# First version of a fused attention, gated-FFN and double layer-norm kernel in raw Bass: five engine programs, hand-placed semaphores, shared PSUM banks and overlaid SBUF phases

A Trainium2 kernel in raw Bass, reviewed for correctness before it was run.

## The reference

~~~python
import numpy as np
import jax
import jax.numpy as jnp
def _softmax(x, axis=-1):
    return jax.nn.softmax(x, axis=axis)
def _gelu(x):
    return jax.nn.gelu(x, approximate=True)
def _silu(x):
    return jax.nn.silu(x)
def _sigmoid(x):
    return jax.nn.sigmoid(x)
def _layernorm(x, axis=-1, eps=1e-05):
    m = jnp.mean(x, axis=axis, keepdims=True)
    v = jnp.var(x, axis=axis, keepdims=True)
    return (x - m) / jnp.sqrt(v + eps)
def _scatter_add(tgt, idx, src, axis=0):
    return tgt.at[idx].add(src)
def _segment_sum(src, seg, n):
    return jax.ops.segment_sum(src, seg, n)
kernel_name = 'mk_seq_postln_d1_jaxref_r8_e421c1'
def setup_inputs(seed: int=0):
    np.random.seed(seed)
    _w = jnp.asarray
    def _L0_attn_setup():
        import jax, jax.numpy as jnp
        import numpy as np
        NEG_INF = -1e+30
        def rotary_pos_emb(x):
            B, T, H, D = x.shape
            exponents = (jnp.arange(0, D, 2)[:D // 2] // D).astype(jnp.float32)
            freqs = 1.0 / jnp.power(jnp.float32(1000.0), exponents)
            theta = jnp.arange(T, dtype=jnp.float32)[:, None] * freqs[None, :]
            cos = jnp.cos(theta)[None, :, None, :]
            sin = jnp.sin(theta)[None, :, None, :]
            xr = x.astype(jnp.float32).reshape(B, T, H, D // 2, 2)
            x0, x1 = (xr[..., 0], xr[..., 1])
            out = jnp.stack([x0 * cos - x1 * sin, x0 * sin + x1 * cos], axis=-1)
            return out.reshape(B, T, H, D).astype(x.dtype)
        def attention_fwd(x, wq, wk, wv, wo, n_heads=32):
            B, T, C = x.shape
            hd = C // n_heads
            xq = (x @ wq.T).reshape(B, T, n_heads, hd)
            xk = (x @ wk.T).reshape(B, T, n_heads, hd)
            xv = (x @ wv.T).reshape(B, T, n_heads, hd)
            xq = rotary_pos_emb(xq)
            xk = rotary_pos_emb(xk)
            scale = hd ** (-0.5)
            scores = jnp.einsum('bqhd,bkhd->bhqk', xq, xk) * scale
            causal = jnp.tril(jnp.ones((T, T), dtype=bool))
            scores = jnp.where(causal[None, None], scores, NEG_INF)
            probs = jax.nn.softmax(scores.astype(jnp.float32), axis=-1).astype(xq.dtype)
            out = jnp.einsum('bhqk,bkhd->bqhd', probs, xv).reshape(B, T, C)
            return out @ wo.T
        key = jax.random.key(seed)
        ks = jax.random.split(key, 5)
        B, T, C = (2, 256, 512)
        s = 0.02
        return {'x': jax.random.normal(ks[0], (B, T, C), jnp.float32), 'wq': jax.random.normal(ks[1], (C, C), jnp.float32) * s, 'wk': jax.random.normal(ks[2], (C, C), jnp.float32) * s, 'wv': jax.random.normal(ks[3], (C, C), jnp.float32) * s, 'wo': jax.random.normal(ks[4], (C, C), jnp.float32) * s}
    _L0_attn_in = _L0_attn_setup()
    def _L0_ffn_setup():
        import jax, jax.numpy as jnp
        import numpy as np
        HIDDEN = 512
        INTER = 1376
        def _ternary_quantize(w):
            scale = jnp.mean(jnp.abs(w))
            return jnp.clip(jnp.round(w / scale), -1.0, 1.0) * scale
        key = jax.random.key(seed)
        kx, kg, ku, kd = jax.random.split(key, 4)
        x = jax.random.normal(kx, (2, 256, HIDDEN), dtype=jnp.float32)
        w_gate = _ternary_quantize(jax.random.normal(kg, (INTER, HIDDEN), dtype=jnp.float32) * 0.02)
        w_up = _ternary_quantize(jax.random.normal(ku, (INTER, HIDDEN), dtype=jnp.float32) * 0.02)
        w_down = _ternary_quantize(jax.random.normal(kd, (HIDDEN, INTER), dtype=jnp.float32) * 0.02)
        return {'x': x, 'w_gate': w_gate, 'w_up': w_up, 'w_down': w_down}
    _L0_ffn_in = _L0_ffn_setup()
    _d = {'L0_attn_x': _L0_attn_in['x'], 'L0_attn_wq': _L0_attn_in['wq'], 'L0_attn_wk': _L0_attn_in['wk'], 'L0_attn_wv': _L0_attn_in['wv'], 'L0_attn_wo': _L0_attn_in['wo'], 'L0_ffn_w_gate': _L0_ffn_in['w_gate'], 'L0_ffn_w_up': _L0_ffn_in['w_up'], 'L0_ffn_w_down': _L0_ffn_in['w_down']}
    _x0 = _d['L0_attn_x']
    _d['L0_attn_x'] = jax.random.normal(jax.random.fold_in(jax.random.key(seed), 1), (4, 256, 512), dtype=_x0.dtype)
    del _x0
    return _d
def reference(L0_attn_x, L0_attn_wq, L0_attn_wk, L0_attn_wv, L0_attn_wo, L0_ffn_w_gate, L0_ffn_w_up, L0_ffn_w_down):
    def _L0_attn_ref(x, wq, wk, wv, wo):
        import jax, jax.numpy as jnp
        import numpy as np
        NEG_INF = -1e+30
        def rotary_pos_emb(x):
            B, T, H, D = x.shape
            exponents = (jnp.arange(0, D, 2)[:D // 2] // D).astype(jnp.float32)
            freqs = 1.0 / jnp.power(jnp.float32(1000.0), exponents)
            theta = jnp.arange(T, dtype=jnp.float32)[:, None] * freqs[None, :]
            cos = jnp.cos(theta)[None, :, None, :]
            sin = jnp.sin(theta)[None, :, None, :]
            xr = x.astype(jnp.float32).reshape(B, T, H, D // 2, 2)
            x0, x1 = (xr[..., 0], xr[..., 1])
            out = jnp.stack([x0 * cos - x1 * sin, x0 * sin + x1 * cos], axis=-1)
            return out.reshape(B, T, H, D).astype(x.dtype)
        def attention_fwd(x, wq, wk, wv, wo, n_heads=32):
            B, T, C = x.shape
            hd = C // n_heads
            xq = (x @ wq.T).reshape(B, T, n_heads, hd)
            xk = (x @ wk.T).reshape(B, T, n_heads, hd)
            xv = (x @ wv.T).reshape(B, T, n_heads, hd)
            xq = rotary_pos_emb(xq)
            xk = rotary_pos_emb(xk)
            scale = hd ** (-0.5)
            scores = jnp.einsum('bqhd,bkhd->bhqk', xq, xk) * scale
            causal = jnp.tril(jnp.ones((T, T), dtype=bool))
            scores = jnp.where(causal[None, None], scores, NEG_INF)
            probs = jax.nn.softmax(scores.astype(jnp.float32), axis=-1).astype(xq.dtype)
            out = jnp.einsum('bhqk,bkhd->bqhd', probs, xv).reshape(B, T, C)
            return out @ wo.T
        return attention_fwd(x, wq, wk, wv, wo)
    def _L0_ffn_ref(x, w_gate, w_up, w_down):
        import jax, jax.numpy as jnp
        import numpy as np
        HIDDEN = 512
        INTER = 1376
        def _ternary_quantize(w):
            scale = jnp.mean(jnp.abs(w))
            return jnp.clip(jnp.round(w / scale), -1.0, 1.0) * scale
        xf = x.astype(jnp.float32) / 128.0
        gate = jnp.einsum('bsh,ih->bsi', xf, w_gate)
        up = jnp.einsum('bsh,ih->bsi', xf, w_up)
        inter = jax.nn.silu(gate) * up
        inter_q = jnp.trunc(jnp.clip(inter * 128.0, -128.0, 127.0)).astype(jnp.int8)
        down = jnp.einsum('bsi,hi->bsh', inter_q.astype(jnp.float32), w_down)
        out = jnp.trunc(jnp.clip(down * 128.0, -128.0, 127.0)).astype(jnp.int8)
        return out
    x = L0_attn_x
    x = _layernorm(x + _L0_attn_ref(x, L0_attn_wq, L0_attn_wk, L0_attn_wv, L0_attn_wo), axis=-1)
    x = _layernorm(x + _L0_ffn_ref(x, L0_ffn_w_gate, L0_ffn_w_up, L0_ffn_w_down), axis=-1)
    return x
_drawn_inputs = setup_inputs
def setup_inputs(seed=0):
    import zlib
    import numpy as np
    out = dict(_drawn_inputs(seed))
    spreads = {}
    factors = {'L0_attn_wq': 8.0, 'L0_attn_wk': 7.902}
    for name, (base, spread) in spreads.items():
        noise = np.random.default_rng([zlib.crc32(name.encode()), seed]).standard_normal(out[name].shape)
        drawn = base * np.exp(spread * noise) if base else spread * noise
        out[name] = jnp.asarray(drawn.astype(out[name].dtype))
    for name, factor in factors.items():
        out[name] = (out[name] * factor).astype(out[name].dtype)
    return out
~~~

## The kernel

A first version; none has passed the check yet.

The kernel computes a whole post-norm transformer layer for four sequences in one launch. Most large float32 products are split into a high and a low float32r part, so that three fast matmuls stand in for one exact product. Attention runs head by head through a software pipeline over PE, DVE and ACT. It gets its softmax denominator from a column of ones in V. The FFN then reuses the attention buffers and PSUM banks, emulates the int8 truncation with the add-a-magic-number rounding, and normalises the result.

~~~python
import concourse.bass as bass
from concourse import mybir
from contextlib import ExitStack
F32 = mybir.dt.float32
F32R = mybir.dt.float32r
ALU = mybir.AluOpType
ACT = mybir.ActivationFunctionType
P = 128
B, T, C, H, D = 4, 256, 512, 32, 16
INTER = 1376
NI = -(-INTER // P)
NT = T // P
NTT = B * NT
NC = C // P
NBLK = H // 2
NG = H // 4
SLOT = 64
KROWS = 3 * D
SW = 3 * P
BIG = 1.0e30
HUGE = 3.0e38
MAGIC = 1.5 * 2.0 ** 23
EPS = 1e-5
HALF = 512
NHALF = B * T // HALF
K_ID = 0
K_MASK = K_ID + P
K_ROT = K_MASK + 2 * P
K_HALF = K_ROT + 4 * NT
NK = K_HALF + 1
R_A, R_S, R_PT, R_QKT, R_SM, R_P, R_PTS = 2, 3, 2, 3, 3, 3, 3
LAG_PT, LAG_AV = 3, 5
A_USES = ["dve"] * 4 + ["act"] * 2 + ["act"] * NG + ["dve"] * NT
V_USE, AV_USE, Y_USE = 4, 6, 6 + NG
def layer(nc, xT, x, wqkvo, wgu, wd, consts, out):
    ctx = ExitStack()
    with ctx:
        def sb(name, shape, dt, where=ctx):
            return where.enter_context(nc.sbuf_tensor(name, shape, dt))
        K = sb("K", [P, NK], F32)
        ident = K[:, K_ID:K_ID + P]
        mask = K[:, K_MASK:K_MASK + 2 * P]
        Y = sb("Y", [P, NTT * C], F32)
        gu_raw = sb("gu_raw", [P, 2, 2 * NC * P], F32)
        wd_raw = sb("wd_raw", [P, 2, C], F32)
        mv = sb("mv", [P, NT, 8], F32)
        st = sb("st", [P, NT, 6], F32)
        ph1 = ctx.enter_context(ExitStack())
        WH = sb("WH", [P, 4, NC, C], F32R, ph1)
        WL = sb("WL", [P, 4, NC, C], F32R, ph1)
        QS = sb("QS", [P, 2, NT, NBLK * P], F32, ph1)
        w_raw = QS[:, :, :, :].rearrange("p a t (c n) -> p (a t) c n", c=NC)
        XR = sb("XR", [P, NC, T], F32, ph1)
        XH = sb("XH", [P, NC, T], F32R, ph1)
        XL = sb("XL", [P, NC, T], F32R, ph1)
        XN = sb("XN", [P, NT, C], F32, ph1)
        T1 = sb("T1", [P, 2, C], F32, ph1)
        RQ = sb("RQ", [P, 2, C], F32, ph1)
        V = sb("V", [P, NT, H, 32], F32, ph1)
        QKT = sb("QKT", [P, R_QKT, 2, T], F32R, ph1)
        SM = sb("SM", [P, R_SM, SW], F32, ph1)
        PR = sb("PR", [P, R_P, SW], F32, ph1)
        PTS = sb("PTS", [P, R_PTS, SW], F32, ph1)
        nb = sb("nb", [P, H, NT], F32, ph1)
        OT = sb("OT", [P, NG, T], F32, ph1)
        rden = sb("rden", [P, 4, H // 2], F32, ph1)
        ON = sb("ON", [P, NT, C], F32, ph1)
        OH = sb("OH", [P, NC, T], F32R, ph1)
        OL = sb("OL", [P, NC, T], F32R, ph1)
        RES = sb("RES", [P, NT, C], F32, ph1)
        ph1.close()
        YH = sb("YH", [P, NC, B * T], F32R)
        YL = sb("YL", [P, NC, B * T], F32R)
        GH = sb("GH", [P, 2, 2 * NC * P], F32R)
        GL = sb("GL", [P, 2, 2 * NC * P], F32R)
        DH = sb("DH", [P, NI, C], F32R)
        DL = sb("DL", [P, NI, C], F32R)
        IQ = sb("IQ", [P, NI * B * T], F32R)
        f_sil = sb("f_sil", [P, 2, HALF], F32)
        f_v = sb("f_v", [P, HALF], F32)
        f_c = sb("f_c", [P, HALF], F32)
        f_r = sb("f_r", [P, HALF], F32)
        f_d = sb("f_d", [P, HALF], F32)
        f_s = sb("f_s", [P, HALF], F32)
        f_e = sb("f_e", [P, HALF], F32)
        z = sb("z", [P, 2, C], F32)
        o = sb("o", [P, 2, C], F32)
        mz = sb("mz", [P, 2, 8], F32)
        sz = sb("sz", [P, 2, 6], F32)
        bank = [ctx.enter_context(nc.psum_tensor(f"bank{i}", [P, 512], F32)) for i in range(8)]
        bA, bTR, bS, bPT = bank[0:2], bank[2], bank[3:6], bank[6:8]
        bYT, bG, bU, bD = bank[0:2], bank[2:4], bank[4:6], bank[6:8]
        names = """k_in w_in w_hi w_lo v_init xt_in xn_in xh xl proj t1 rope stack v_sb tr qkt sc sm pr pt pts pv ot
                   ob on oT oh ol yp res ln_dve ln_var ln_rstd y_out
                   yt yh yl gu_in wd_in gu_hi gu_lo wd_hi wd_lo g_mm u_mm sil f_dve f_r_ready f_sgn iq
                   dn d_sb o_dve o_r o_sgn z_var z_rstd z_out stored""".split()
        S = {n: ctx.enter_context(nc.semaphore("s_" + n)) for n in names}
        block = ctx.enter_context(nc.Block())
        per = {e: A_USES.count(e) for e in ("dve", "act")}
        def a_reader(k):
            if k < V_USE:
                return "rope", k + 1, 4
            if k < AV_USE:
                return "v_sb", k - V_USE + 1, 2
            if k < Y_USE:
                return "ot", k - AV_USE + 1, NG
            return "res", k - Y_USE + 1, NT
        def heads_schedule():
            return range(H + LAG_AV)
        @block.sync
        def _(sp):
            sp.dma_start(K[:, :], consts).then_inc(S["k_in"], 16)
            with sp.Fori(0, B) as b:
                sp.wait_ge(S["xl"], b)
                sp.dma_start(XR[:, :, :], xT[bass.ds(b, 1)].rearrange("o (c p) t -> p (o c) t", p=P)).then_inc(S["xt_in"], 16)
                sp.wait_ge(S["res"], b * NT)
                sp.dma_start(XN[:, :, :], x[bass.ds(b, 1)].rearrange("o (t p) c -> p (o t) c", p=P)).then_inc(S["xn_in"], 16)
            def weights(i, slot, first):
                if not first:
                    sp.wait_ge(S["gu_lo"], i - 1)
                    sp.wait_ge(S["wd_lo"], i - 1)
                sp.dma_start(gu_raw[:, slot, :], wgu[bass.ds(i, 1)].rearrange("o p n -> p (o n)")).then_inc(S["gu_in"], 16)
                sp.dma_start(wd_raw[:, slot, :], wd[bass.ds(i, 1)].rearrange("o p n -> p (o n)")).then_inc(S["wd_in"], 16)
            weights(0, 0, True)
            weights(1, 1, True)
            with sp.Fori(2, NI - 1, 2) as i:
                weights(i, 0, False)
                weights(i + 1, 1, False)
            weights(NI - 1, 0, False)
            for t in range(NTT):
                sp.wait_ge(S["z_out"], t + 1)
                sp.dma_start(out[t * P:(t + 1) * P, :], o[:, t % 2, :]).then_inc(S["stored"], 16)
            sp.wait_ge(S["stored"], 16 * NTT)
        @block.gpsimd
        def _(pool):
            for w in range(4):
                pool.dma_start(w_raw[:, w, :, :], wqkvo[w].rearrange("(c p) n -> p c n", p=P)).then_inc(S["w_in"], 16)
            with pool.Fori(0, B) as b:
                pool.wait_ge(S["xh"], b + 1)
                nc.gpsimd.tensor_tensor(XL[:, :, :], XR[:, :, :], XH[:, :, :].bitcast(F32), ALU.subtract).then_inc(S["xl"], 1)
                for n in range(4):
                    a, t = divmod(n, NT)
                    pool.wait_ge(S["rope"], b * 4 + n + 1)
                    pool.wait_ge(S["tr"], b * NBLK)
                    pool.wait_ge(S["w_lo"], 4)
                    q = RQ[:, n % 2, :].rearrange("p (h d) -> p h d", d=D)
                    s = QS[:, a, t, :].rearrange("p (h k d) -> p h k d", k=4, d=D)
                    for k in (0, 1 if a == 0 else 2):
                        last = nc.gpsimd.tensor_copy(s[:, :, k, :].bitcast(F32R), q)
                    last.then_inc(S["stack"], 1)
                    pool.wait_ge(S["stack"], b * 8 + 2 * n + 1)
                    nc.gpsimd.tensor_tensor(s[:, :, 2 if a == 0 else 1, :], q, s[:, :, 0, :], ALU.subtract).then_inc(S["stack"], 1)
                for t in range(NT):
                    pool.wait_ge(S["ln_var"], b * NT + t + 1)
                    nc.gpsimd.tensor_tensor(mv[:, t, 3:4], mv[:, t, 2:3], K[:, K_HALF:K_HALF + 1], ALU.pow).then_inc(S["ln_rstd"], 1)
            pool.wait_ge(S["y_out"], NTT)
            def split(i, slot, first):
                pool.wait_ge(S["gu_hi"], i + 1)
                if not first:
                    pool.wait_ge(S["u_mm"], NHALF * (i - 1))
                nc.gpsimd.tensor_tensor(GL[:, slot, :], gu_raw[:, slot, :], GH[:, slot, :].bitcast(F32), ALU.subtract).then_inc(S["gu_lo"], 1)
                pool.wait_ge(S["wd_hi"], i + 1)
                at = bass.ds(i, 1)
                nc.gpsimd.tensor_tensor(DL[:, at, :].rearrange("p o n -> p (o n)"), wd_raw[:, slot, :],
                                        DH[:, at, :].rearrange("p o n -> p (o n)").bitcast(F32), ALU.subtract).then_inc(S["wd_lo"], 1)
            split(0, 0, True)
            split(1, 1, True)
            with pool.Fori(2, NI - 1, 2) as i:
                split(i, 0, False)
                split(i + 1, 1, False)
            split(NI - 1, 0, False)
            for t in range(NTT):
                pool.wait_ge(S["z_var"], t + 1)
                nc.gpsimd.tensor_tensor(mz[:, t % 2, 3:4], mz[:, t % 2, 2:3], K[:, K_HALF:K_HALF + 1], ALU.pow).then_inc(S["z_rstd"], 1)
        @block.scalar
        def _(act):
            for w in range(4):
                act.wait_ge(S["w_in"], 16 * (w + 1))
                nc.scalar.activation(WH[:, w, :, :], w_raw[:, w, :, :], ACT.Copy).then_inc(S["w_hi"], 1)
            act.wait_ge(S["k_in"], 16)
            with act.Fori(0, B) as b:
                act.wait_ge(S["xt_in"], b * 16 + 16)
                act.wait_ge(S["proj"], b * 6)
                nc.scalar.activation(XH[:, :, :], XR[:, :, :], ACT.Copy).then_inc(S["xh"], 1)
                for n in range(4):
                    a, t = divmod(n, NT)
                    act.wait_ge(S["proj"], b * 6 + n + 1)
                    act.wait_ge(S["rope"], b * 4 + max(n - 1, 0))
                    sin = K[:, K_ROT + 4 * t + 2 * a + 1:K_ROT + 4 * t + 2 * a + 2]
                    nc.scalar.activation(T1[:, n % 2, :], bA[n % 2][:, :], ACT.Copy, scale=sin).then_inc(S["t1"], 1)
                for t in range(NT):
                    act.wait_ge(S["proj"], b * 6 + 4 + t + 1)
                    act.wait_ge(S["v_init"], 2)
                    nc.scalar.activation(V[:, t, :, 0:D], bA[(V_USE + t) % 2][:, :].rearrange("p (h d) -> p h d", d=D),
                                         ACT.Copy).then_inc(S["v_sb"], 1)
                def qkt(j):
                    act.wait_ge(S["tr"], b * NBLK + j + 1)
                    act.wait_ge(S["sc"], b * H + max(2 * (j - R_QKT + 1), 0))
                    nc.scalar.activation(QKT[:, j % R_QKT, :, :], bTR[:, :].rearrange("p (a t) -> p a t", a=2),
                                         ACT.Copy).then_inc(S["qkt"], 1)
                def exps(h):
                    act.wait_ge(S["sm"], b * H + h + 1)
                    act.wait_ge(S["pt"], b * H + max(h - R_P + 1, 0))
                    for t in range(NT):
                        cols = slice(0, P) if t == 0 else slice(P, SW)
                        last = nc.scalar.activation(PR[:, h % R_P, cols], SM[:, h % R_SM, cols], ACT.Exp,
                                                    bias=nb[:, h, t:t + 1], scale=-1.0)
                    last.then_inc(S["pr"], 1)
                def ot(g):
                    act.wait_ge(S["pv"], b * H + 4 * (g + 1))
                    nc.scalar.activation(OT[:, g, :], bA[(AV_USE + g) % 2][:, 0:T], ACT.Copy).then_inc(S["ot"], 1)
                qkt(0)
                qkt(1)
                for s in heads_schedule():
                    if s % 2 == 0 and s // 2 + 2 < NBLK:
                        qkt(s // 2 + 2)
                    if s < H:
                        exps(s)
                    if s >= LAG_AV + 3 and (s - LAG_AV) % 4 == 3:
                        ot((s - LAG_AV) // 4)
                for k in range(2):
                    act.wait_ge(S["oT"], b * 2 + k + 1)
                    act.wait_ge(S["yp"], b * NT)
                    nc.scalar.activation(OH[:, 2 * k:2 * k + 2, :], bPT[k][:, :].rearrange("p (c t) -> p c t", c=2),
                                         ACT.Copy).then_inc(S["oh"], 1)
            act.wait_ge(S["y_out"], NTT)
            for t in range(NTT):
                act.wait_ge(S["yt"], t + 1)
                nc.scalar.activation(YH[:, :, t * P:(t + 1) * P], bYT[t % 2][:, :].rearrange("p (c t) -> p c t", c=NC),
                                     ACT.Copy).then_inc(S["yh"], 1)
            def split(i, slot, first):
                act.wait_ge(S["gu_in"], 16 * i + 16)
                if not first:
                    act.wait_ge(S["u_mm"], NHALF * (i - 1))
                nc.scalar.activation(GH[:, slot, :], gu_raw[:, slot, :], ACT.Copy).then_inc(S["gu_hi"], 1)
                act.wait_ge(S["wd_in"], 16 * i + 16)
                at = bass.ds(i, 1)
                nc.scalar.activation(DH[:, at, :].rearrange("p o n -> p (o n)"), wd_raw[:, slot, :], ACT.Copy).then_inc(S["wd_hi"], 1)
            def gate(i, half):
                act.wait_ge(S["g_mm"], NHALF * i + half + 1)
                nc.scalar.activation(f_sil[:, half, :], bG[half][:, :], ACT.Silu, scale=1.0 / 128).then_inc(S["sil"], 1)
                act.wait_ge(S["f_r_ready"], NHALF * i + half + 1)
                nc.scalar.activation(f_s[:, :], f_r[:, :], ACT.Sign).then_inc(S["f_sgn"], 1)
            split(0, 0, True)
            split(1, 1, True)
            with act.Fori(0, NI - 3, 2) as i:
                for u in range(2):
                    for half in range(NHALF):
                        gate(i + u, half)
                    split(i + u + 2, u, False)
            for half in range(NHALF):
                gate(NI - 3, half)
            split(NI - 1, 0, False)
            for i in (NI - 2, NI - 1):
                for half in range(NHALF):
                    gate(i, half)
            for t in range(NTT):
                act.wait_ge(S["dn"], t + 1)
                nc.scalar.activation(f_sil[:, t % 2, :], bD[t % 2][:, :], ACT.Copy, scale=128.0).then_inc(S["d_sb"], 1)
                act.wait_ge(S["o_r"], t + 1)
                nc.scalar.activation(f_s[:, :], f_r[:, :], ACT.Sign).then_inc(S["o_sgn"], 1)
        @block.vector
        def _(dve):
            nc.vector.memset(V[:, :, :, :], 0.0).then_inc(S["v_init"], 1)
            dve.wait_ge(S["v_init"], 1)
            nc.vector.memset(V[:, :, :, D:D + 1], 1.0).then_inc(S["v_init"], 1)
            for w in range(4):
                dve.wait_ge(S["w_hi"], w + 1)
                nc.vector.tensor_tensor(WL[:, w, :, :], w_raw[:, w, :, :], WH[:, w, :, :].bitcast(F32), ALU.subtract).then_inc(S["w_lo"], 1)
            dve.wait_ge(S["w_lo"], 4)
            nc.vector.memset(QS[:, :, :, :].rearrange("p a t (h k) -> p (a t h) k", k=SLOT)[:, :, KROWS:SLOT], 0.0).then_inc(S["v_init"], 1)
            dve.wait_ge(S["k_in"], 16)
            with dve.Fori(0, B) as b:
                for n in range(4):
                    a, t = divmod(n, NT)
                    dve.wait_ge(S["t1"], b * 4 + n + 1)
                    dve.wait_ge(S["stack"], b * 8 + 2 * max(n - 1, 0))
                    cos = K[:, K_ROT + 4 * t + 2 * a:K_ROT + 4 * t + 2 * a + 1]
                    src = bA[n % 2][:, :].rearrange("p (h e d) -> p h e d", e=2, d=D // 2)
                    sn = T1[:, n % 2, :].rearrange("p (h e d) -> p h e d", e=2, d=D // 2)
                    dst = RQ[:, n % 2, :].rearrange("p (h e d) -> p h e d", e=2, d=D // 2)
                    nc.vector.scalar_tensor_tensor(out=dst[:, :, 0, :], in0=src[:, :, 0, :], scalar=cos, in1=sn[:, :, 1, :],
                                                   op0=ALU.mult, op1=ALU.subtract)
                    nc.vector.scalar_tensor_tensor(out=dst[:, :, 1, :], in0=src[:, :, 1, :], scalar=cos, in1=sn[:, :, 0, :],
                                                   op0=ALU.mult, op1=ALU.add).then_inc(S["rope"], 1)
                def scores(h):
                    dve.wait_ge(S["sc"], b * H + h + 1)
                    dve.wait_ge(S["pr"], b * H + max(h - R_SM + 1, 0))
                    dve.wait_ge(S["k_in"], 16)
                    for t in range(NT):
                        cols = slice(0, P) if t == 0 else slice(P, SW)
                        m = mask[:, P:2 * P] if t == 0 else mask
                        last = nc.vector.tensor_tensor_reduce(out=SM[:, h % R_SM, cols], in0=bS[h % R_S][:, cols], in1=m, scale=1.0,
                                                              scalar=HUGE, op0=ALU.add, op1=ALU.min, accum_out=nb[:, h, t:t + 1])
                    last.then_inc(S["sm"], 1)
                def pts(h):
                    dve.wait_ge(S["pt"], b * H + h + 1)
                    dve.wait_ge(S["pv"], b * H + max(h - R_PTS + 1, 0))
                    nc.vector.tensor_copy(PTS[:, h % R_PTS, :], bPT[h % R_PT][:, 0:SW]).then_inc(S["pts"], 1)
                for s in heads_schedule():
                    if s < H:
                        scores(s)
                    if LAG_PT <= s < H + LAG_PT:
                        pts(s - LAG_PT)
                for u in range(4):
                    half, t = divmod(u, NT)
                    dve.wait_ge(S["ob"], b * 4 + u + 1)
                    src = bS[(H + u) % R_S][:, :].rearrange("p (h d) -> p h d", d=32)
                    nc.vector.reciprocal(rden[:, u, :].rearrange("p (h o) -> p h o", o=1), src[:, :, D:D + 1]).then_inc(S["on"], 1)
                    dve.wait_ge(S["on"], b * 8 + 2 * u + 1)
                    nc.vector.tensor_tensor(ON[:, t, half * (C // 2):(half + 1) * (C // 2)].rearrange("p (h d) -> p h d", d=D),
                                            src[:, :, 0:D], rden[:, u, :].rearrange("p (h o) -> p h o", o=1).broadcast_to((P, H // 2, D)),
                                            ALU.mult).then_inc(S["on"], 1)
                for k in range(2):
                    dve.wait_ge(S["oh"], b * 2 + k + 1)
                    nc.vector.tensor_tensor(OL[:, 2 * k:2 * k + 2, :], bPT[k][:, :].rearrange("p (c t) -> p c t", c=2),
                                            OH[:, 2 * k:2 * k + 2, :].bitcast(F32), ALU.subtract).then_inc(S["ol"], 1)
                dve.wait_ge(S["xn_in"], b * 16 + 16)
                for t in range(NT):
                    dve.wait_ge(S["yp"], b * NT + t + 1)
                    nc.vector.tensor_tensor(RES[:, t, :], bA[(Y_USE + t) % 2][:, :], XN[:, t, :], ALU.add).then_inc(S["res"], 1)
                    dve.wait_ge(S["res"], b * NT + t + 1)
                    nc.vector.bn_stats(st[:, t, :], RES[:, t, :]).then_inc(S["ln_dve"], 1)
                    dve.wait_ge(S["ln_dve"], b * 2 * NT + 2 * t + 1)
                    dve.wait_ge(S["k_in"], 16)
                    nc.vector.bn_aggr(mv[:, t, 0:2], st[:, t, :]).then_inc(S["ln_dve"], 1)
                    dve.wait_ge(S["ln_dve"], b * 2 * NT + 2 * t + 2)
                    nc.vector.tensor_scalar(mv[:, t, 2:3], mv[:, t, 1:2], EPS, None, ALU.add).then_inc(S["ln_var"], 1)
                for t in range(NT):
                    dve.wait_ge(S["ln_rstd"], b * NT + t + 1)
                    nc.vector.tensor_scalar(Y[:, bass.ds(b * (NT * C) + t * C, C)], RES[:, t, :], mv[:, t, 0:1], mv[:, t, 3:4],
                                            ALU.subtract, ALU.mult).then_inc(S["y_out"], 1)
            for t in range(NTT):
                dve.wait_ge(S["yh"], t + 1)
                nc.vector.tensor_tensor(YL[:, :, t * P:(t + 1) * P], bYT[t % 2][:, :].rearrange("p (c t) -> p c t", c=NC),
                                        YH[:, :, t * P:(t + 1) * P].bitcast(F32), ALU.subtract).then_inc(S["yl"], 1)
            def truncate(n, ready, sgn, sgn_value, chain, base, dst, v):
                k = [base]
                def link(ins):
                    ins.then_inc(chain, 1)
                    k[0] += 1
                    dve.wait_ge(chain, k[0])
                link(nc.vector.tensor_scalar(f_c[:, :], v, -128.0, 127.0, ALU.max, ALU.min))
                nc.vector.tensor_scalar(f_r[:, :], f_c[:, :], MAGIC, -MAGIC, ALU.add, ALU.add).then_inc(ready, 1)
                dve.wait_ge(ready, sgn_value)
                link(nc.vector.tensor_tensor(f_d[:, :], f_r[:, :], f_c[:, :], ALU.subtract))
                link(nc.vector.tensor_tensor(f_e[:, :], f_d[:, :], f_r[:, :], ALU.mult))
                dve.wait_ge(sgn, sgn_value)
                link(nc.vector.scalar_tensor_tensor(out=f_d[:, :], in0=f_e[:, :], scalar=0.0, in1=f_s[:, :], op0=ALU.is_gt, op1=ALU.mult))
                return nc.vector.tensor_tensor(dst, f_r[:, :], f_d[:, :], ALU.subtract)
            def inner(i, half):
                n = NHALF * i + half
                dve.wait_ge(S["sil"], n + 1)
                dve.wait_ge(S["u_mm"], n + 1)
                nc.vector.tensor_tensor(f_v[:, :], f_sil[:, half, :], bU[half][:, :], ALU.mult).then_inc(S["f_dve"], 1)
                dve.wait_ge(S["f_dve"], n * 5 + 1)
                at = i * (B * T) + half * HALF
                dst = IQ[:, bass.ds(at, HALF)]
                truncate(n, S["f_r_ready"], S["f_sgn"], n + 1, S["f_dve"], n * 5 + 1, dst, f_v[:, :]).then_inc(S["iq"], 1)
            with dve.Fori(0, NI - 1, 2) as i:
                for u in range(2):
                    for half in range(NHALF):
                        inner(i + u, half)
            for half in range(NHALF):
                inner(NI - 1, half)
            for t in range(NTT):
                dve.wait_ge(S["d_sb"], t + 1)
                base = t * 8
                r = t % 2
                truncate(t, S["o_r"], S["o_sgn"], t + 1, S["o_dve"], base, f_v[:, :], f_sil[:, r, :]).then_inc(S["o_dve"], 1)
                dve.wait_ge(S["o_dve"], base + 5)
                nc.vector.tensor_tensor(z[:, r, :], f_v[:, :], Y[:, t * C:(t + 1) * C], ALU.add).then_inc(S["o_dve"], 1)
                dve.wait_ge(S["o_dve"], base + 6)
                nc.vector.bn_stats(sz[:, r, :], z[:, r, :]).then_inc(S["o_dve"], 1)
                dve.wait_ge(S["o_dve"], base + 7)
                nc.vector.bn_aggr(mz[:, r, 0:2], sz[:, r, :]).then_inc(S["o_dve"], 1)
                dve.wait_ge(S["o_dve"], base + 8)
                nc.vector.tensor_scalar(mz[:, r, 2:3], mz[:, r, 1:2], EPS, None, ALU.add).then_inc(S["z_var"], 1)
                dve.wait_ge(S["z_rstd"], t + 1)
                if t >= 2:
                    dve.wait_ge(S["stored"], 16 * (t - 1))
                nc.vector.tensor_scalar(o[:, r, :], z[:, r, :], mz[:, r, 0:1], mz[:, r, 3:4], ALU.subtract, ALU.mult).then_inc(S["z_out"], 1)
        @block.tensor
        def _(pe):
            def three(dst, ah, al, bh, bl, n):
                for c in range(n):
                    nc.tensor.matmul(dst, ah(c), bh(c), start=(c == 0), stop=False)
                    nc.tensor.matmul(dst, ah(c), bl(c), start=False, stop=False)
                    last = nc.tensor.matmul(dst, al(c), bh(c), start=False, stop=(c == n - 1))
                return last
            pe.wait_ge(S["k_in"], 16)
            pe.wait_ge(S["v_init"], 3)
            with pe.Fori(0, B) as b:
                def a_free(k):
                    if k >= R_A:
                        name, count, per_b = a_reader(k - R_A)
                        pe.wait_ge(S[name], b * per_b + count)
                    else:
                        pe.wait_ge(S["res"], b * NT)
                pe.wait_ge(S["xh"], b + 1)
                pe.wait_ge(S["xl"], b + 1)
                for n in range(6):
                    w, t = divmod(n, NT)
                    a_free(n)
                    pe.wait_ge(S["w_lo"], w + 1)
                    tok = slice(t * P, (t + 1) * P)
                    three(bA[n % 2][:, :], lambda c: XH[:, c, tok], lambda c: XL[:, c, tok],
                          lambda c: WH[:, w, c, :], lambda c: WL[:, w, c, :], NC).then_inc(S["proj"], 1)
                def stack_t(j):
                    if j == 0:
                        pe.wait_ge(S["stack"], b * 8 + 8)
                    pe.wait_ge(S["qkt"], b * NBLK + j)
                    for a in range(2):
                        for t in range(NT):
                            last = nc.tensor.transpose(bTR[:, a * T + t * P:a * T + (t + 1) * P], QS[:, a, t, j * P:(j + 1) * P], ident)
                    last.then_inc(S["tr"], 1)
                def scores(h):
                    j, half = divmod(h, 2)
                    rows = slice(half * SLOT, half * SLOT + KROWS)
                    pe.wait_ge(S["qkt"], b * NBLK + j + 1)
                    pe.wait_ge(S["sm"], b * H + max(h - R_S + 1, 0))
                    if h < R_S:
                        pe.wait_ge(S["on"], b * 8)
                    q = QKT[rows, j % R_QKT, 0, :]
                    k = QKT[rows, j % R_QKT, 1, :]
                    nc.tensor.matmul(bS[h % R_S][:, 0:P], q[:, 0:P], k[:, 0:P], start=True, stop=True)
                    nc.tensor.matmul(bS[h % R_S][:, P:SW], q[:, P:T], k[:, 0:T], start=True, stop=True).then_inc(S["sc"], 1)
                def probs_t(h):
                    pe.wait_ge(S["pr"], b * H + h + 1)
                    pe.wait_ge(S["pts"], b * H + max(h - R_PT + 1, 0))
                    if h < R_PT:
                        pe.wait_ge(S["ol"], b * 2)
                    for i in range(3):
                        last = nc.tensor.transpose(bPT[h % R_PT][:, i * P:(i + 1) * P], PR[:, h % R_P, i * P:(i + 1) * P], ident)
                    last.then_inc(S["pt"], 1)
                def pv(h):
                    g, r = divmod(h, 4)
                    if r == 0:
                        a_free(AV_USE + g)
                    pe.wait_ge(S["pts"], b * H + h + 1)
                    if h == 0:
                        pe.wait_ge(S["v_sb"], b * 2 + 2)
                    dst = bA[(AV_USE + g) % 2][32 * r:32 * r + 32, 0:T]
                    p = PTS[:, h % R_PTS, :]
                    nc.tensor.matmul(dst, V[:, 0, h, :], p[:, 0:T], start=True, stop=False)
                    nc.tensor.matmul(dst[:, P:T], V[:, 1, h, :], p[:, T:SW], start=False, stop=True).then_inc(S["pv"], 1)
                stack_t(0)
                stack_t(1)
                for s in heads_schedule():
                    if s % 2 == 0 and s // 2 + 2 < NBLK:
                        stack_t(s // 2 + 2)
                    if s < H:
                        scores(s)
                    if LAG_PT <= s < H + LAG_PT:
                        probs_t(s - LAG_PT)
                    if s >= LAG_AV:
                        pv(s - LAG_AV)
                for u in range(4):
                    half, t = divmod(u, NT)
                    pe.wait_ge(S["ot"], b * NG + (half + 1) * (NG // 2))
                    pe.wait_ge(S["sm"], b * H + H)
                    if u >= R_S:
                        pe.wait_ge(S["on"], b * 8 + 2 * (u - R_S + 1))
                    for g in range(NG // 2):
                        last = nc.tensor.transpose(bS[(H + u) % R_S][:, g * P:(g + 1) * P],
                                                   OT[:, half * (NG // 2) + g, t * P:(t + 1) * P], ident)
                    last.then_inc(S["ob"], 1)
                for k in range(2):
                    pe.wait_ge(S["on"], b * 8 + 4 * (k + 1))
                    pe.wait_ge(S["pts"], b * H + H)
                    for i in range(2):
                        for t in range(NT):
                            c = 2 * k + i
                            last = nc.tensor.transpose(bPT[k][:, i * T + t * P:i * T + (t + 1) * P], ON[:, t, c * P:(c + 1) * P], ident)
                    last.then_inc(S["oT"], 1)
                pe.wait_ge(S["ol"], b * 2 + 2)
                for t in range(NT):
                    a_free(Y_USE + t)
                    tok = slice(t * P, (t + 1) * P)
                    three(bA[(Y_USE + t) % 2][:, :], lambda c: OH[:, c, tok], lambda c: OL[:, c, tok],
                          lambda c: WH[:, 3, c, :], lambda c: WL[:, 3, c, :], NC).then_inc(S["yp"], 1)
            for t in range(NTT):
                pe.wait_ge(S["y_out"], t + 1)
                if t >= 2:
                    pe.wait_ge(S["yl"], t - 1)
                for c in range(NC):
                    last = nc.tensor.transpose(bYT[t % 2][:, c * P:(c + 1) * P], Y[:, t * C + c * P:t * C + (c + 1) * P], ident)
                last.then_inc(S["yt"], 1)
            def up(i, slot, first):
                pe.wait_ge(S["gu_lo"], i + 1)
                for half in range(NHALF):
                    n = NHALF * i + half
                    tok = slice(half * HALF, (half + 1) * HALF)
                    if first:
                        pe.wait_ge(S["yl"], (half + 1) * NTT // NHALF)
                    for k, (dst, done, read) in enumerate(((bG, "g_mm", "sil"), (bU, "u_mm", "f_r_ready"))):
                        if not first:
                            pe.wait_ge(S[read], n - 1)
                        w = [m[:, slot, :].rearrange("p (k c n) -> p k c n", k=2, c=NC) for m in (GH, GL)]
                        three(dst[half][:, :], lambda c: w[0][:, k, c, :], lambda c: w[1][:, k, c, :],
                              lambda c: YH[:, c, tok], lambda c: YL[:, c, tok], NC).then_inc(S[done], 1)
            up(0, 0, True)
            up(1, 1, False)
            with pe.Fori(2, NI - 1, 2) as i:
                up(i, 0, False)
                up(i + 1, 1, False)
            up(NI - 1, 0, False)
            pe.wait_ge(S["iq"], NHALF * NI)
            pe.wait_ge(S["wd_lo"], NI)
            for t in range(NTT):
                if t >= 2:
                    pe.wait_ge(S["d_sb"], t - 1)
                for i in range(NI):
                    a = IQ[:, i * B * T + t * P:i * B * T + (t + 1) * P]
                    nc.tensor.matmul(bD[t % 2][:, :], a, DH[:, i, :], start=(i == 0), stop=False)
                    last = nc.tensor.matmul(bD[t % 2][:, :], a, DL[:, i, :], start=False, stop=(i == NI - 1))
                last.then_inc(S["dn"], 1)
def kernel(**inputs):
    import numpy as np
    import concourse.bacc as bacc
    from concourse.bass_utils import run_bass_kernel_spmd
    def pairs_apart(w):
        return w.reshape(H, D // 2, 2, C).transpose(0, 2, 1, 3).reshape(C, C)
    def padded(w):
        return np.concatenate([w, np.zeros((NI * P - INTER, C), w.dtype)])
    a = {k: np.asarray(v) for k, v in inputs.items()}
    xs = a["L0_attn_x"]
    wqkvo = np.stack([pairs_apart(a["L0_attn_wq"]).T, pairs_apart(a["L0_attn_wk"]).T, a["L0_attn_wv"].T, a["L0_attn_wo"].T])
    gu = np.stack([padded(a["L0_ffn_w_gate"]), padded(a["L0_ffn_w_up"])])
    gu = gu.reshape(2, NI, P, NC, P).transpose(1, 4, 0, 3, 2).reshape(NI, P, 2 * NC * P)
    wd = padded(a["L0_ffn_w_down"].T).reshape(NI, P, C)
    k = np.zeros((P, NK), np.float32)
    k[:, K_ID:K_ID + P] = np.eye(P)
    k[:, K_MASK + P:K_MASK + 2 * P] = np.triu(np.full((P, P), BIG), 1)
    theta = np.arange(T, dtype=np.float32).reshape(NT, P)
    for t in range(NT):
        for j, v in enumerate((-D ** -0.5 * np.cos(theta[t]), -D ** -0.5 * np.sin(theta[t]), np.cos(theta[t]), np.sin(theta[t]))):
            k[:, K_ROT + 4 * t + j] = v
    k[:, K_HALF] = -0.5
    nc = bacc.Bacc("TRN2", target_bir_lowering=False, num_devices=1)
    arrays, args = {}, []
    for name, v in (("xT", xs.transpose(0, 2, 1)), ("x", xs), ("wqkvo", wqkvo), ("wgu", gu), ("wd", wd), ("consts", k)):
        v = np.ascontiguousarray(v)
        arrays[name] = v
        args.append(nc.dram_tensor(name, v.shape, mybir.dt.from_np(v.dtype), kind="ExternalInput").ap())
    args.append(nc.dram_tensor("out", (B * T, C), F32, kind="ExternalOutput").ap())
    layer(nc, *args)
    r = run_bass_kernel_spmd(nc, [arrays], core_ids=[0])
    return r.results[0]["out"].reshape(B, T, C)
~~~

## The check

The check is the build for the chip, then a run in the instruction-level simulator with its race detector on. The run must end, and the outputs must be finite and agree with the reference within bounds. The ways it can end:

A. it passes
B. a data race: two accesses to the same memory (SBUF, PSUM or DRAM) that nothing orders, a PSUM bank conflict among them
C. a semaphore race: a wait that different increments can meet, or an increment or clear that is not ordered with a wait and can change what the wait sees
D. deadlock or hang: instructions wait on each other for ever, whether the build finds the cycle, the simulator stops, or the run times out
E. NaN or inf turns up in an output or on the way
F. wrong values: finite, but they differ from the reference by more than the check allows
G. a read of memory that was never written or still holds another tile's data, or an access out of bounds
H. the build refuses the kernel: no space, an operand or instruction that the hardware rules do not allow, or a check of the builder such as low-precision accumulation
I. the chip stops the program with an error

## The review, before the run

**Space.** The persistent tensors take about 30.4 KB per partition and phase one about 176 KB. The total of about 206 KB fits under roughly 213 KB. Phase two needs about 164 KB on top of the persistent part. The overlay is guarded on Pool and ACT by `wait_ge(S["y_out"], NTT)`. DVE and PE reach the new buffers only through semaphores that follow it.

**Attention pipeline.** The ring waits match their ring sizes.
- QKT (3 slots): `qkt(j)` waits for `sc` at 2(j-2), the count after both heads of block j-3.
- SM, PR and PTS (3 slots): each wait is h-2.
- bPT (2 banks): the wait is h-1. bS (3 banks): `sm` at h-2.
- `stack` gains 8 per batch, `on` 8, `ln_dve` 4 and `proj` 6, and every wait uses the same multiple.
- With lags 3 and 5, no step needs a later step of another engine. `ot(g)` runs at step 4g+8, where PE issues `pv(4g+3)`. No deadlock was found.

**FFN.** NI is 11, so the step-2 loops plus their tails cover 0 to 10 once each. `f_dve` gains 5 per half and `o_dve` 8 per tile, as waited. The GH and GL slots wait for `u_mm` at 2(i-1). f_sil, f_r and f_s are protected through `f_r_ready` and `f_sgn`.

**Layouts and numerics.** The stacked q rows [hi, hi, lo] against k rows [hi, lo, hi] give the three wanted products. The negated query makes `min` give -max, and `scale=-1.0` restores the sign. The rotary frequency is 1 for every pair, as in the reference. The QS pads and V are memset, so no NaN is read.

**PSUM start flags.** The four heads of a `pv` group lie in different quadrants, so their zero regions are separate, as the Trainium skill's PSUM page describes.

**Bank A across the phase boundary.** This is the place that deserves the least trust. `bA` and `bYT` are both `bank[0:2]`. Inside the batch loop, reuse is guarded by `a_free`: uses 0 and 1 of the next batch wait for `res` at `b * NT`. After the loop nothing takes over that role.

PE leaves batch 3 after the two output projections into bA[0] and bA[1]. DVE must still read both in `nc.vector.tensor_tensor(RES[:, t, :], bA[(Y_USE + t) % 2][:, :], XN...)`. PE goes on to the Y transposes with `pe.wait_ge(S["y_out"], t + 1)`, and for t = 0 and 1 that asks only for 1 and 2.

Batch 0 already raised `y_out` to 2, so both waits pass at once. The other guard, `yl`, starts at `if t >= 2`. PE's last news from DVE is `ol` at 8, which comes before either RES of batch 3.

So PE's transposes into bank 0 and bank 1 are unordered with the batch-3 RES reads. Bank 1 is the tighter case: DVE may read it only once `yp` reaches 8, and PE is four transposes away from overwriting it. These are conflicting accesses to the same bytes, and also PE and DVE in one bank and quadrant. A wait for `res` at NTT, or for `y_out` at NTT, before the first transpose would order them.

**Other doubts.** The four `w_in` loads share a semaphore while all are in flight. So do the first two `gu_in` loads, the first two `wd_in` loads, and adjacent `stored` DMAs. The skill's DMA page says partial increments of a later transfer can then satisfy an earlier wait. This is a hazard on the chip, but in-order treatment of one queue would hide it from a checker. Build risks are the `pv` output at partition 96, float32r operands starting at partition 64, and `pow` on Pool.

Chances: A 5%, B 67%, C 9%, D 2%, E 1%, F 3%, G 2%, H 10%, I 1%.

Forecast: B

## The result

The version failed with a semaphore race.

~~~text
SemaphoreRace: Activation (I-283) waits for semaphore $101 s_w_in >= 16, which can be met by Pool (I-132) (incremented it to 16) and also by Pool (I-135) (incremented it to 64): on hardware the wait may pass after either.
~~~

## The repair

A later version passed the same check. Against the failing version:

~~~diff
--- before.py
+++ after.py
@@ -90,10 +90,10 @@
         bank = [ctx.enter_context(nc.psum_tensor(f"bank{i}", [P, 512], F32)) for i in range(8)]
         bA, bTR, bS, bPT = bank[0:2], bank[2], bank[3:6], bank[6:8]
         bYT, bG, bU, bD = bank[0:2], bank[2:4], bank[4:6], bank[6:8]
-        names = """k_in w_in w_hi w_lo v_init xt_in xn_in xh xl proj t1 rope stack v_sb tr qkt sc sm pr pt pts pv ot
+        names = """k_in pool_tick dve_tick w_in0 w_in1 w_in2 w_in3 w_hi w_lo v_init xt_in xn_in xh xl proj t1 rope stack v_sb tr qkt sc sm pr pt pts pv ot
                    ob on oT oh ol yp res ln_dve ln_var ln_rstd y_out
-                   yt yh yl gu_in wd_in gu_hi gu_lo wd_hi wd_lo g_mm u_mm sil f_dve f_r_ready f_sgn iq
-                   dn d_sb o_dve o_r o_sgn z_var z_rstd z_out stored""".split()
+                   yt yh yl gu_in0 gu_in1 wd_in0 wd_in1 gu_hi gu_lo wd_hi wd_lo g_mm u_mm sil f_dve f_r_ready f_sgn iq
+                   dn d_sb o_dve o_r o_sgn z_var z_rstd z_out stored0 stored1""".split()
         S = {n: ctx.enter_context(nc.semaphore("s_" + n)) for n in names}
         block = ctx.enter_context(nc.Block())
         per = {e: A_USES.count(e) for e in ("dve", "act")}
@@ -119,8 +119,8 @@
                 if not first:
                     sp.wait_ge(S["gu_lo"], i - 1)
                     sp.wait_ge(S["wd_lo"], i - 1)
-                sp.dma_start(gu_raw[:, slot, :], wgu[bass.ds(i, 1)].rearrange("o p n -> p (o n)")).then_inc(S["gu_in"], 16)
-                sp.dma_start(wd_raw[:, slot, :], wd[bass.ds(i, 1)].rearrange("o p n -> p (o n)")).then_inc(S["wd_in"], 16)
+                sp.dma_start(gu_raw[:, slot, :], wgu[bass.ds(i, 1)].rearrange("o p n -> p (o n)")).then_inc(S[f"gu_in{slot}"], 16)
+                sp.dma_start(wd_raw[:, slot, :], wd[bass.ds(i, 1)].rearrange("o p n -> p (o n)")).then_inc(S[f"wd_in{slot}"], 16)
             weights(0, 0, True)
             weights(1, 1, True)
             with sp.Fori(2, NI - 1, 2) as i:
@@ -129,20 +129,22 @@
             weights(NI - 1, 0, False)
             for t in range(NTT):
                 sp.wait_ge(S["z_out"], t + 1)
-                sp.dma_start(out[t * P:(t + 1) * P, :], o[:, t % 2, :]).then_inc(S["stored"], 16)
-            sp.wait_ge(S["stored"], 16 * NTT)
+                sp.dma_start(out[t * P:(t + 1) * P, :], o[:, t % 2, :]).then_inc(S[f"stored{t % 2}"], 16)
+            for r in range(2):
+                sp.wait_ge(S[f"stored{r}"], 16 * NTT // 2)
         @block.gpsimd
         def _(pool):
             for w in range(4):
-                pool.dma_start(w_raw[:, w, :, :], wqkvo[w].rearrange("(c p) n -> p c n", p=P)).then_inc(S["w_in"], 16)
+                pool.dma_start(w_raw[:, w, :, :], wqkvo[w].rearrange("(c p) n -> p c n", p=P)).then_inc(S[f"w_in{w}"], 16)
             with pool.Fori(0, B) as b:
                 pool.wait_ge(S["xh"], b + 1)
                 nc.gpsimd.tensor_tensor(XL[:, :, :], XR[:, :, :], XH[:, :, :].bitcast(F32), ALU.subtract).then_inc(S["xl"], 1)
                 for n in range(4):
                     a, t = divmod(n, NT)
+                    pool.wait_ge(S["w_lo"], 4)
                     pool.wait_ge(S["rope"], b * 4 + n + 1)
                     pool.wait_ge(S["tr"], b * NBLK)
-                    pool.wait_ge(S["w_lo"], 4)
+                    pool.sem_inc(S["pool_tick"], 1)
                     q = RQ[:, n % 2, :].rearrange("p (h d) -> p h d", d=D)
                     s = QS[:, a, t, :].rearrange("p (h k d) -> p h k d", k=4, d=D)
                     for k in (0, 1 if a == 0 else 2):
@@ -175,7 +177,7 @@
         @block.scalar
         def _(act):
             for w in range(4):
-                act.wait_ge(S["w_in"], 16 * (w + 1))
+                act.wait_ge(S[f"w_in{w}"], 16)
                 nc.scalar.activation(WH[:, w, :, :], w_raw[:, w, :, :], ACT.Copy).then_inc(S["w_hi"], 1)
             act.wait_ge(S["k_in"], 16)
             with act.Fori(0, B) as b:
@@ -229,11 +231,11 @@
                 nc.scalar.activation(YH[:, :, t * P:(t + 1) * P], bYT[t % 2][:, :].rearrange("p (c t) -> p c t", c=NC),
                                      ACT.Copy).then_inc(S["yh"], 1)
             def split(i, slot, first):
-                act.wait_ge(S["gu_in"], 16 * i + 16)
+                act.wait_ge(S[f"gu_in{slot}"], (i - slot) * 8 + 16)
                 if not first:
                     act.wait_ge(S["u_mm"], NHALF * (i - 1))
                 nc.scalar.activation(GH[:, slot, :], gu_raw[:, slot, :], ACT.Copy).then_inc(S["gu_hi"], 1)
-                act.wait_ge(S["wd_in"], 16 * i + 16)
+                act.wait_ge(S[f"wd_in{slot}"], (i - slot) * 8 + 16)
                 at = bass.ds(i, 1)
                 nc.scalar.activation(DH[:, at, :].rearrange("p o n -> p (o n)"), wd_raw[:, slot, :], ACT.Copy).then_inc(S["wd_hi"], 1)
             def gate(i, half):
@@ -286,7 +288,7 @@
                 def scores(h):
                     dve.wait_ge(S["sc"], b * H + h + 1)
                     dve.wait_ge(S["pr"], b * H + max(h - R_SM + 1, 0))
-                    dve.wait_ge(S["k_in"], 16)
+                    dve.sem_inc(S["dve_tick"], 1)
                     for t in range(NT):
                         cols = slice(0, P) if t == 0 else slice(P, SW)
                         m = mask[:, P:2 * P] if t == 0 else mask
@@ -322,7 +324,7 @@
                     dve.wait_ge(S["res"], b * NT + t + 1)
                     nc.vector.bn_stats(st[:, t, :], RES[:, t, :]).then_inc(S["ln_dve"], 1)
                     dve.wait_ge(S["ln_dve"], b * 2 * NT + 2 * t + 1)
-                    dve.wait_ge(S["k_in"], 16)
+                    dve.sem_inc(S["dve_tick"], 1)
                     nc.vector.bn_aggr(mv[:, t, 0:2], st[:, t, :]).then_inc(S["ln_dve"], 1)
                     dve.wait_ge(S["ln_dve"], b * 2 * NT + 2 * t + 2)
                     nc.vector.tensor_scalar(mv[:, t, 2:3], mv[:, t, 1:2], EPS, None, ALU.add).then_inc(S["ln_var"], 1)
@@ -378,7 +380,7 @@
                 nc.vector.tensor_scalar(mz[:, r, 2:3], mz[:, r, 1:2], EPS, None, ALU.add).then_inc(S["z_var"], 1)
                 dve.wait_ge(S["z_rstd"], t + 1)
                 if t >= 2:
-                    dve.wait_ge(S["stored"], 16 * (t - 1))
+                    dve.wait_ge(S[f"stored{r}"], 16 * (t // 2))
                 nc.vector.tensor_scalar(o[:, r, :], z[:, r, :], mz[:, r, 0:1], mz[:, r, 3:4], ALU.subtract, ALU.mult).then_inc(S["z_out"], 1)
         @block.tensor
         def _(pe):
@@ -479,6 +481,7 @@
                     tok = slice(t * P, (t + 1) * P)
                     three(bA[(Y_USE + t) % 2][:, :], lambda c: OH[:, c, tok], lambda c: OL[:, c, tok],
                           lambda c: WH[:, 3, c, :], lambda c: WL[:, 3, c, :], NC).then_inc(S["yp"], 1)
+            pe.wait_ge(S["res"], NTT)
             for t in range(NTT):
                 pe.wait_ge(S["y_out"], t + 1)
                 if t >= 2:
~~~

## Which parts matter

Each of these was run through the same check:

- the repair without its part at lines 289 to 325 (from `dve.wait_ge(S["k_in"], 16)`) of the failing version: passed the check

## Why

**The fault.** Pool issues the four weight loads in one loop, `for w in range(4): pool.dma_start(w_raw[:, w, :, :], ...).then_inc(S["w_in"], 16)`. There is no wait between them, so all four can be in flight together. All four raise the same semaphore.

ACT then runs `act.wait_ge(S["w_in"], 16 * (w + 1))` with the values 16, 32, 48 and 64. The first of these is meant to say that load 0 has landed. What it tests is only that 16 increments have arrived, from whichever loads.

The Trainium skill's page "DMA: Bandwidth & Descriptors" says that each participating DMA engine adds 1 as its own share lands. For a DMA issued from GpSimd, all 16 engines do so. Four engines from each of the four loads already make 4 × 4 = 16, with no load complete. The waits for 32 and 48 have the same weakness. The wait for 64 is sound, because 64 needs every increment of all four loads.

**The message.** Counted in issue order, the loads bring the semaphore to 16, 32, 48 and 64. I-132, which "incremented it to 16", is therefore the first load, and I-135, which brought it to 64, is the fourth. Nothing orders the fourth load's increments after the ACT wait, so either can meet `>= 16`. That is the race reported.

**What removes it.** The names `w_in0` to `w_in3`, the load's `then_inc(S[f"w_in{w}"], 16)` and ACT's `act.wait_ge(S[f"w_in{w}"], 16)` go together. Each semaphore now has one load, so 16 can only mean that this load has landed. This is a cure, not a way of quieting the checker.

**The same shape elsewhere.** By reading, three more groups had it.
- The loads on `gu_in` and on `wd_in` for slots 0 and 1 are issued back to back, and later loads are held only by `gu_lo` and `wd_lo` at `i - 1`, so the load before may still be in flight.
- For `stored`, the wait at t = 2 asks for 16 while stores 0 and 1 can both be pending.

The repair splits these by slot. In `(i - slot) * 8 + 16`, slot 0 gives 16 at i = 0 and 32 at i = 2, and slot 1 gives 16 at i = 1. A slot's next load waits until its previous one has been consumed, so one DMA per semaphore is in flight. For the stores, `16 * (t // 2)` does the same. No run shows that the checker would have reported these groups alone (not run).

**What has nothing to do with it.** The part at lines 289 to 325 replaces two `dve.wait_ge(S["k_in"], 16)` by `dve.sem_inc(S["dve_tick"], 1)`. The repair without it passed, so it is not needed. The moved `w_lo` wait and `pool_tick` do not touch the reported semaphore. The same waits still precede the same copies. Whether that part is needed for anything was not run.

**A second hazard.** `pe.wait_ge(S["res"], NTT)` answers another problem. PE's first two Y transposes into banks 0 and 1 waited only for `y_out` at 1 and 2, which batch 0 had already reached. DVE could still be reading batch 3's projection from those banks into RES. `res` rises B × NT = 8 = NTT times, so the new wait orders them. By the code this is a real missing order, but the check stopped on the semaphore first. Whether it would have failed alone was not run.

## On a chip

It could do harm on a chip: ACT's first wait could pass with parts of `w_raw[:, 0]` not yet landed, so `WH` would be built from stale bytes. This rests on the Trainium skill's page "DMA: Bandwidth & Descriptors", which reports stale partitions observed on trn2 when two DMAs in flight shared one semaphore.

## The review in hindsight

The review named the cause but chose another letter. Under "Other doubts" it says: "The four `w_in` loads share a semaphore while all are in flight", and it draws the right rule about partial increments. The step that went wrong follows: "in-order treatment of one queue would hide it from a checker." Nothing in the code or the pages supports that assumption. The DMA page says completion is not FIFO per issuing engine and that partial counts from a later DMA can fill an earlier wait. The check's own terms list a wait that different increments can meet, which is exactly this wait.

The review had already set the four unguarded `dma_start` calls against their waits. Holding that against the check's wording for a semaphore race would have pointed to C. The hazard also sits in the first lines of Pool and ACT, well before the end of the batch loop.

The forecast rested on the bank hand-over after the batch loop. That reasoning holds by the code, and the repair adds one of the two waits the review proposed, `res` at NTT. It was not what the check reported. The review also named the `gu_in`, `wd_in` and `stored` groups that the repair splits.

## What to carry to other kernels

For every DMA semaphore, count how many DMAs on it can be in flight when a wait is tested that asks for less than all of them together would bring. If there is more than one, and the later ones are not held until the one meant has been waited for, the wait does not name a transfer, even when all come from one engine in program order. Give each in-flight slot its own semaphore, and show that a slot's next DMA is issued only after its previous one was waited for and, for a load, its data was read. The race detector reported this pattern here, so it should not be set aside as a hazard for the chip alone.
